# A change to a kernel

A Trainium2 kernel in raw Bass. Each change is traced through the code before it is run; then its result is given, and at the end why.

## The inputs

From the reference program:

~~~python
kernel_name = 'mk_xattn_seq_d1_seqx_r4_4a12cb'
~~~

The reference program's inputs, by name, type and shape:

~~~text
x: float32 [4, 512, 320]
ctx_2048: float32 [4, 512, 512]
fside_Bx4x4_0: float32 [4, 4, 4]
L0_xattn_w_q: float32 [320, 320]
L0_xattn_w_k: float32 [512, 320]
L0_xattn_w_v: float32 [512, 320]
L0_xattn_w_k_ip: float32 [512, 320]
L0_xattn_w_v_ip: float32 [512, 320]
L0_xattn_w_out: float32 [320, 320]
L0_xattn_b_out: float32 [320]
~~~

## The kernel

This version passes the check below. Parts that the changes do not touch are left out, as marked.

~~~python
import concourse.bass as bass
from concourse import mybir
from contextlib import ExitStack
def cross_attention_kernel(
    nc: bass.Bass,
    x: bass.AP,
    x_t: bass.AP,
    ctx_t: bass.AP,
    ctx_ip_t: bass.AP,
    bbox: bass.AP,
    w_q: bass.AP,
    w_k: bass.AP,
# ... lines 13 to 20 left out
):
# ... lines 22 to 26 left out
    B, S, D = x.shape
    C = ctx_t.shape[1]
    H, DH, NIP = 20, D // 20, 8
    T = ctx_t.shape[2] - NIP
    NEG = -10000.0
    GH = 4
    NG = H // GH
    NT = 4
    QT, KT = S // NT, T // NT
    HT = 128 // DH
    NC = C // 128
    TILES = [(t, min(128, D - 128 * t)) for t in range((D + 127) // 128)]
    ND = len(TILES)
    PAIRS = [(0, 0), (1, 0), (2, 0), (0, 1), (1, 1), (0, 2), (1, 2)]
    SR = DH * len(PAIRS)
    STEPS, SLOTS = NG * NT, GH
    UNITS = STEPS * SLOTS
# ... lines 44 to 58 stand in the diff
                + [("v", i) for i in range(NT)] + [("mt", 0)])
    EPILOGUE = [("pt", 0), ("pt", 1)] + [("oip", i) for i in range(ND)]
    PROJ = [("q", 0), ("k", 0), ("q", 1), ("k", 1), ("qk", 2)]
    NP = len(PROJ)
    def plan(has_last, has_next):
        def kept(task):
            if task[0] in NEXT or task in (("mt", 0), ("ips", 0)):
                return has_next
            return has_last or task[0] not in LAST
# ... lines 68 to 78 stand in the diff
        return b - 1 if task[0] in LAST else b
    class Turns:
        def __init__(self, tasks, half, odd):
            self.place = {task: n for n, task in enumerate(tasks)}
            self.half, self.odd, self.count = half, odd, len(tasks)
        def has(self, task):
            return task in self.place
        def bank(self, task):
            return (self.place[task] + self.odd) % 2
        def uses(self, task):
            return self.half + (self.place[task] + self.odd) // 2
        def done(self, task):
            return self.half * 2 + self.odd + self.place[task] + 1
    N0 = len(PROLOGUE)
    N1 = len(plan(False, True))
    NB = len(PLAN)
    assert NB % 2 == 0
    def turns(b, has_last, has_next):
        tasks = [plan(has_last, has_next)[at] for at in sorted(plan(has_last, has_next))]
        if not has_last:
            return Turns(tasks, N0 // 2, N0 % 2)
        return Turns(tasks, (N0 + N1) // 2 + (b - 1) * (NB // 2), (N0 + N1) % 2)
    PRO = Turns(PROLOGUE, 0, 0)
    before_end = N0 + N1 + (B - 2) * NB + len(plan(True, False))
    EPI = Turns(EPILOGUE, before_end // 2, before_end % 2)
    ctx = ExitStack()
    with ctx:
# ... lines 106 to 109 left out
        def sem(name):
            return ctx.enter_context(nc.semaphore(name))
        wq = sb("wq", [128, ND, D])
        wk = sb("wk", [128, NC, D])
        wv = sb("wv", [128, NC, D])
        wo = sb("wo", [128, ND, D])
# ... lines 116 to 119 left out
        xT = sb("xT", [128, ND, S])
        cT = sb("cT", [128, NC, T + NIP])
# ... lines 122 to 136 left out
        oT = sb("oT", [128, ND, S])
        xres = sb("xres", [128, NT, D])
        ob = sb("ob", [128, NT, D])
        tail_inv = sb("tail_inv", [128, S])
        tail_num = sb("tail_num", [128, S])
        cipT = sb("cipT", [128, NC, B * NIP])
# ... lines 143 to 148 left out
        ips = sb("ips", [128, NT, H * NIP])
# ... lines 150 to 165 left out
        pv_bank = [pb(f"pv_bank{i}") for i in range(2)]
        work = [pb(f"work{i}") for i in range(2)]
        tail_bank = mx_bank + st_bank
        x_in, c_in, xres_in = sem("x_in"), sem("c_in"), sem("xres_in")
        wq_in, wk_in, wv_in, wo_in = sem("wq_in"), sem("wk_in"), sem("wv_in"), sem("wo_in")
        wip_in, eye_in, box_in, cip_in, bias_in = (sem("wip_in"), sem("eye_in"), sem("box_in"),
                                                   sem("cip_in"), sem("bias_in"))
        zeroed_v, zeroed_p, idb_made = sem("zeroed_v"), sem("zeroed_p"), sem("idb_made")
        work_done = sem("work_done")
        work_free = [sem(f"work_free{i}") for i in range(2)]
        first_part = sem("first_part")
        parts_made = sem("parts_made")
        second_part = sem("second_part")
        parts_out = [sem(f"parts_out{i}") for i in range(NP)]
        stacked = [sem(f"stacked{t}") for t in range(ND)]
        values_made = sem("values_made")
        mx_done, mx_read = sem("mx_done"), sem("mx_read")
        m_step, m_parts = sem("m_step"), sem("m_parts")
        m_rows = sem("m_rows")
        st_done, exp_done, pv_done = sem("st_done"), sem("exp_done"), sem("pv_done")
        og_made, og_out = sem("og_made"), sem("og_out")
        placed = [sem(f"placed{t}") for t in range(ND)]
        den_in, den_inv, den_out, normed = sem("den_in"), sem("den_inv"), sem("den_out"), sem("normed")
        kip_first, kip_step, kip_parts, kip_out, kip_in = (sem("kip_first"), sem("kip_step"),
                                                           sem("kip_parts"), sem("kip_out"), sem("kip_in"))
        vip_out, vblocks_in, vb_made = sem("vip_out"), sem("vblocks_in"), sem("vb_made")
        box_step, mask_made = sem("box_step"), sem("mask_made")
        ip_masked, ip_max, ip_shifted, ip_exp, ip_step, ip_inv, ip_probs = (
            sem("ip_masked"), sem("ip_max"), sem("ip_shifted"), sem("ip_exp"), sem("ip_step"),
# ... lines 195 to 201 stand in the diff
        @block.sync
        def _(sp):
            def load_x(b):
                for t, rows in TILES:
                    sp.dma_start(xT[0:rows, t, :], x_t[b, 128 * t:128 * t + rows]).then_inc(x_in, 16)
            def load_ctx(b):
                sp.dma_start(cT[:, :, :], ctx_t[b].rearrange("(c p) n -> p c n", p=128)).then_inc(c_in, 16)
            def store_parts(i, b):
                sp.wait_ge(parts_made, NP * b + i + 1)
                if not (isinstance(b, int) and b == 0):
                    sp.wait_ge(stacked[i // 2], 16 * 2 * len(PAIRS) * b)
                sp.dma_start(parts_d[i].rearrange("i r s -> r i s"), parts[:, i]).then_inc(parts_out[i], 16)
            def fill_stack(kind, t, b, units_done, slots=range(len(PAIRS))):
                rows = TILES[t][1]
                tile, r = (2 * t + kind, 0) if rows == 128 else (NP - 1, kind * rows)
                stack, width = (qst, S) if kind == 0 else (kst, T)
                sp.wait_ge(parts_out[tile], 16 * (b + 1))
                if units_done is None:
# ... lines 220 to 231 left out
            def put_maxima(g, tn):
                which = ("mt", g)
                sp.wait_ge(work_free[tn.bank(which)], tn.uses(which) + 1)
                sp.dma_start(qst[SR:SR + 3, g * GH:(g + 1) * GH, :].rearrange("i h s -> i (h s)"),
                             mT[:, :]).then_inc(m_rows, 16)
            def place_output(b, g, tn=None):
                n = NG * b + g
                sp.wait_ge(og_made, n + 1)
                read = ("oip", g // 2)
                if g % 2 == 0 and tn is not None and tn.has(read):
                    sp.wait_ge(work_free[tn.bank(read)], tn.uses(read) + 1)
                sp.dma_start(og_d[g].rearrange("j c d s -> (j c d) s"), og[:, g % 2]).then_inc(og_out, 16)
                sp.wait_ge(og_out, 16 * (n + 1))
                t, r = g // 2, (g % 2) * GH * DH
                sp.dma_start(denc[:, g % 2, :], og_d[g, :, 1, 0].rearrange("j (r w) -> j r w", r=128 // GH)).then_inc(den_in, 16)
                sp.dma_start(num[r:r + GH * DH, t, :], og_d[g, :, 0]).then_inc(placed[t], 16)
            def spread_den(b, g):
# ... lines 249 to 251 left out
                sp.dma_start(den_d[g].rearrange("j (r w) -> j r w", r=128 // GH), denc[:, g % 2, :]).then_inc(den_out, 16)
                sp.wait_ge(den_out, 16 * (n + 1))
                sp.dma_start(den[r:r + GH * DH, t, :],
                             den_d[g].unsqueeze(1).broadcast_to([GH, DH, S])).then_inc(placed[t], 16)
            def load_residual(b):
                sp.dma_start(xres[:, :, :], x[b].rearrange("(n p) d -> p n d", p=QT)).then_inc(xres_in, 16)
            def store_output(b, i, tn):
                sp.wait_ge(work_free[tn.bank(("f", i))], tn.uses(("f", i)) + 1)
                sp.dma_start(out[b, i * QT:(i + 1) * QT], ob[:, i]).then_inc(stored, 16)
            def stack_ip_keys():
                sp.wait_ge(kip_parts, 1)
                for t, rows in TILES:
                    sp.dma_start(kip_d[:, 128 * t:128 * t + rows].rearrange("i r m -> r i m"),
                                 kipp[0:rows, :, t]).then_inc(kip_out, 16)
                sp.wait_ge(kip_out, 16 * ND)
                for slot, pair in enumerate(PAIRS):
                    sp.dma_start(kipst[slot * DH:(slot + 1) * DH, :, :],
                                 kip_d[pair[1]].rearrange("(h d) m -> d h m", d=DH)).then_inc(kip_in, 16)
            def store_ip_values(tn):
                sp.wait_ge(work_free[tn.bank(("vip", 0))], tn.uses(("vip", 0)) + 1)
                sp.dma_start(vip_d, vips[:, :]).then_inc(vip_out, 16)
            def lay_blocks():
                sp.wait_ge(vip_out, 16)
                sp.wait_ge(zeroed_p, 3)
                for h in range(H):
                    t, r = h // HT, h % (2 * HT) * NIP
                    sp.dma_start(vblocks[r:r + NIP, :, t, h % HT * DH:(h % HT + 1) * DH],
                                 vip_d.rearrange("(b k) c -> k b c", k=NIP)[:, :, h * DH:(h + 1) * DH]).then_inc(vblocks_in, 16)
            def iteration(b, has_last, has_next):
                tn = turns(b, has_last, has_next)
                for s in range(STEPS):
                    if s % 4 == 2 and tn.has(("mt", (s + 2) // 4 % NG)):
                        put_maxima((s + 2) // 4 % NG, tn)
                    if s == 0 and has_last:
                        place_output(b - 1, NG - 1)
                    if s == 1 and has_last:
                        fill_stacks(2, b, UNITS * b)
                    if s == 2 and has_last:
# ... lines 290 to 301 stand in the diff
                    if s == 17 and has_last:
                        for i in range(NT - 1 if has_next else NT):
                            store_output(b - 1, i, tn)
                        if not has_next:
                            load_residual(b)
                    if s == 8 and has_next:
                        fill_stacks(0, b + 1, UNITS * b + 32)
                        for i in range(2, NP):
                            store_parts(i, b + 1)
# ... lines 311 to 316 stand in the diff
                            sp.wait_ge(work_done, tn.done(("v", NT - 1)))
                            load_ctx(b + 2)
                    if s == STEPS - 1:
                        spread_den(b, NG - 2)
                if has_last and has_next:
                    store_output(b - 1, NT - 1, tn)
                if has_next:
                    load_residual(b)
            sp.dma_start(wq[:, 0:2, :], w_q[0:256].rearrange("(t p) d -> p t d", p=128)).then_inc(wq_in, 16)
            sp.dma_start(wq[0:TILES[-1][1], ND - 1, :], w_q[256:D]).then_inc(wq_in, 16)
            load_x(0)
            load_ctx(0)
            sp.dma_start(cipT[:, :, :], ctx_ip_t.rearrange("(c p) m -> p c m", p=128)).then_inc(cip_in, 16)
# ... lines 330 to 338 left out
            put_maxima(0, PRO)
# ... lines 340 to 344 left out
            for t, rows in TILES:
                sp.dma_start(wo[0:rows, t, :], w_out[128 * t:128 * t + rows]).then_inc(wo_in, 16)
            sp.dma_start(bias[:, :], b_out.unsqueeze(0).broadcast_to([128, D])).then_inc(bias_in, 16)
# ... lines 348 to 351 left out
            for i in range(NT):
                sp.wait_ge(tail_ob, i + 1)
                sp.dma_start(out[B - 1, i * QT:(i + 1) * QT], ob[:, i]).then_inc(stored, 16)
            sp.wait_ge(stored, 16 * NT * B)
            for t in range(ND):
                sp.wait_ge(stacked[t], 16 * 2 * len(PAIRS) * B)
        @block.tensor
# ... lines 359 to 395 stand in the diff
                elif kind in ("ips", "ips_first"):
                    if kind == "ips_first":
                        pe.wait_ge(kip_in, 16 * len(PAIRS))
                    for n in range(NT):
                        for j in range(GH):
                            h = i * GH + j
                            last = nc.tensor.matmul(bank[:, (n * GH + j) * NIP:(n * GH + j + 1) * NIP],
                                                    qst[0:SR, h, n * QT:(n + 1) * QT],
                                                    kipst[:, h, NIP * b:NIP * b + NIP],
                                                    start=True, stop=True)
                elif kind == "pt":
                    pe.wait_ge(ip_probs, b + 1)
                    cols = min(128, H * NIP - 128 * i)
                    for n in range(NT):
                        last = nc.tensor.transpose(bank[0:cols, n * QT:(n + 1) * QT],
                                                   ipp[:, n, 128 * i:128 * i + cols], idf[:, :])
                elif kind == "oip":
                    if i == 0:
                        taken(("pt", 0), tn)
                        taken(("pt", 1), tn)
                        pe.wait_ge(vb_made, b + 1)
# ... lines 417 to 443 stand in the diff
                i = UNITS * b + s * SLOTS + j
                if kt == 0 and j == 0:
                    pe.wait_ge(m_rows, 16 * (NG * b + g + 1))
                if not (isinstance(i, int) and i < 2):
                    pe.wait_ge(exp_done, i - 1)
                nc.tensor.matmul(st_bank[j % 2][0:KT, :], kst[:, h, kt * KT:(kt + 1) * KT], qst[:, h, :],
                                 start=True, stop=True).then_inc(st_done, 1)
            def mx(b, u, j):
                g, n = u // NT, u % NT
                h = g * GH + j
                i = UNITS * b + u * SLOTS + j
                if n == 0 and j == 0 and g % 2 == 0:
                    pe.wait_ge(stacked[g // 2], 16 * 2 * len(PAIRS) * (b + 1))
                if not (isinstance(i, int) and i < 2):
                    pe.wait_ge(mx_read, i - 1)
                nc.tensor.matmul(mx_bank[j % 2][:, 0:T], qst[0:SR, h, n * QT:(n + 1) * QT], kst[0:SR, h, :],
                                 start=True, stop=True).then_inc(mx_done, 1)
            def pv(b, s):
                g, kt = s // NT, s % NT
                if kt == 0:
                    pe.wait_ge(values_made, NG * b + g + 1)
                    earlier = NG * b + g - {0: 1, 1: 3}.get(g, 2)
                    if not (isinstance(earlier, int) and earlier < 0):
                        pe.wait_ge(og_made, earlier + 1)
                pe.wait_ge(exp_done, UNITS * b + (s + 1) * SLOTS)
                for j in range(GH):
                    last = nc.tensor.matmul(pv_bank[g % 2][32 * j:32 * (j + 1), :], vaug[:, kt, g * GH + j, :],
                                            P[:, s % 2, j, :], start=(kt == 0), stop=(kt == NT - 1))
# ... lines 472 to 478 stand in the diff
                        u = s + LEAD
                        if u < STEPS:
# ... lines 481 to 489 stand in the diff
            pe.wait_ge(zeroed_v, 4)
            pe.wait_ge(wq_in, 32)
            for which in PROLOGUE:
                if which == ("k", 0):
                    pe.wait_ge(wk_in, 16)
                if which == ("v", 0):
# ... lines 496 to 502 stand in the diff
            iteration(0, False, True)
            for b in range(1, B - 1):
                iteration(b, True, True)
            iteration(B - 1, True, False)
            for which in EPILOGUE[:2]:
                task(which, B - 1, EPI)
            pe.wait_ge(og_made, NG * B)
            pe.wait_ge(pick_made, 1)
            for c in (1, 0):
                nc.tensor.matmul(pv_bank[c][0:GH * DH, :], pick[:, c, :], og[:, (NG - 1) % 2, :],
                                 start=True, stop=True).then_inc(picked, 1)
            for which in EPILOGUE[2:]:
                task(which, B - 1, EPI)
            pe.wait_ge(mx_read, UNITS * B)
            pe.wait_ge(exp_done, UNITS * B)
            for t in range(ND):
                if t < ND - 1:
                    taken(("oip", t), EPI)
                for i in range(NT):
                    if t == ND - 1:
                        pe.wait_ge(tail_made, i + 1)
                    last = nc.tensor.matmul(tail_bank[i][:, 0:D], oT[:, t, i * QT:(i + 1) * QT], wo[:, t, :],
                                            start=(t == 0), stop=(t == ND - 1))
                    if t == ND - 1:
                        last.then_inc(tail_f, 1)
        @block.scalar
        def _(act):
            def copy_out(dst, src, which, tn):
                nc.scalar.activation(dst, src, ACT.Copy).then_inc(work_free[tn.bank(which)], 1)
            def task(which, b, tn):
                kind, i = which
                if kind in ("oip", "f"):
                    return
                bank = work[tn.bank(which)]
                act.wait_ge(work_done, tn.done(which))
                if which in PROJ:
                    n = PROJ.index(which)
                    if not (isinstance(b, int) and b == 0):
                        act.wait_ge(parts_out[n], 16 * b)
                    nc.scalar.activation(parts[:, n, 0, :], bank[:, :], ACT.Copy).then_inc(first_part, 1)
                elif kind == "v":
                    if i == 0 and not (isinstance(b, int) and b == 0):
                        act.wait_ge(values_made, NG * b)
                    copy_out(vst[:, i, :], bank[0:KT, 0:D], which, tn)
                elif kind == "mt":
                    n = NG * b + i
                    if not (isinstance(n, int) and n == 0):
                        act.wait_ge(m_rows, 16 * n)
                    copy_out(mT[:, :], bank[:, :].bitcast(bf16)[0:3 * GH * NT, 0:128], which, tn)
                elif kind in ("ips", "ips_first"):
                    if not (isinstance(b, int) and b == 0):
                        act.wait_ge(ip_masked, b)
                    nc.scalar.activation(ips[:, :, i * GH * NIP:(i + 1) * GH * NIP],
                                         bank[:, 0:NT * GH * NIP].rearrange("p (n c) -> p n c", n=NT),
                                         ACT.Copy, scale=SCALE).then_inc(work_free[tn.bank(which)], 1)
                elif kind == "pt":
                    cols = min(128, H * NIP - 128 * i)
                    copy_out(pT[0:cols, i, :], bank[0:cols, :], which, tn)
                elif kind == "kip":
                    for t, rows in TILES:
                        nc.scalar.activation(kipp[0:rows, 0, t], bank[0:rows, t * B * NIP:(t + 1) * B * NIP],
                                             ACT.Copy).then_inc(kip_first, 1)
                elif kind == "vip":
                    copy_out(vips[:, :], bank[0:B * NIP, 0:D], which, tn)
            def exp(b, s, j):
                i = UNITS * b + s * SLOTS + j
                act.wait_ge(st_done, i + 1)
                step = STEPS * b + s
                if j == 0 and not (isinstance(step, int) and step < 2):
                    act.wait_ge(pv_done, step - 1)
                nc.scalar.activation(P[:, s % 2, j, :], st_bank[j % 2][0:KT, :], ACT.Exp,
                                     scale=SCALE).then_inc(exp_done, 1)
            def take_output(b, g):
                n = NG * b + g
                act.wait_ge(pv_done, NT * (n + 1))
                earlier = n - {0: 1, 1: 3}.get(g, 2)
                if not (isinstance(earlier, int) and earlier < 0):
                    act.wait_ge(og_out, 16 * (earlier + 1))
# ... lines 581 to 592 stand in the diff
                        if (s, j) == (17, 0):
                            act.wait_ge(ip_shifted, b + 1)
                            nc.scalar.activation(ipp[:, :, :], ipp[:, :, :], ACT.Exp).then_inc(ip_exp, 1)
                take_output(b, NG - 1)
            act.dma_start(wk[:, :, :], w_k.rearrange("(c p) d -> p c d", p=128)).then_inc(wk_in, 16)
            act.dma_start(boxes[:, :, :, :].rearrange("p b m c -> p (b m c)"),
                          bbox.rearrange("b m c -> (b m c)").unsqueeze(0).broadcast_to([128, B * 16])).then_inc(box_in, 16)
            act.dma_start(gxy[:, :, :], grid.rearrange("(n p) c -> p n c", p=QT)).then_inc(box_in, 16)
            act.wait_ge(c_in, 16)
            act.dma_start(wip[:, :, :], w_k_ip.rearrange("(c p) d -> p c d", p=128)).then_inc(wip_in, 16)
            act.dma_start(wv[:, :, :], w_v.rearrange("(c p) d -> p c d", p=128)).then_inc(wv_in, 16)
            for which in PROLOGUE:
                task(which, 0, PRO)
                if which == ("v", 0):
                    act.dma_start(wip[:, :, :], w_v_ip.rearrange("(c p) d -> p c d", p=128)).then_inc(wip_in, 16)
# ... lines 608 to 611 left out
            for which in EPILOGUE:
                task(which, B - 1, EPI)
        @block.vector
        def _(dve):
            def task(which, b, tn):
                kind, i = which
                if kind not in ("q", "k", "qk", "oip", "f", "kip"):
                    return
                bank = work[tn.bank(which)]
                free = work_free[tn.bank(which)]
                if which in PROJ:
                    p = PROJ.index(which)
                    n = NP * b + p
                    dve.wait_ge(first_part, n + 1)
                    if not (isinstance(n, int) and n < 2):
                        dve.wait_ge(parts_made, n if p == 0 else n - 1)
                    nc.vector.tensor_tensor(resid[:, p % 2, :], bank[:, :], parts[:, p, 0, :],
                                            ALU.subtract).then_inc(free, 1)
                    dve.wait_ge(free, tn.uses(which) + 1)
                    nc.vector.tensor_copy(parts[:, p, 1, :], resid[:, p % 2, :]).then_inc(second_part, 1)
                elif kind == "oip":
                    rows = TILES[i][1]
                    dve.wait_ge(work_done, tn.done(which))
                    dve.wait_ge(normed, ND * b + i + 1)
                    nc.vector.tensor_tensor(oT[0:rows, i, :], bank[0:rows, :], num[0:rows, i, :],
                                            ALU.add).then_inc(free, 1)
                elif kind == "f":
                    dve.wait_ge(work_done, tn.done(which))
                    if i == 0:
                        dve.wait_ge(res_made, b + 1)
                        if not (isinstance(b, int) and b == 0):
                            dve.wait_ge(stored, 16 * NT * b)
                    nc.vector.tensor_tensor(ob[:, i, :], bank[:, 0:D], xres[:, i, :], ALU.add).then_inc(free, 1)
                elif kind == "kip":
                    w = B * NIP
                    dve.wait_ge(kip_first, ND)
                    for t, rows in TILES:
                        nc.vector.tensor_tensor(kipr[0:rows, t], bank[0:rows, t * w:(t + 1) * w],
                                                kipp[0:rows, 0, t], ALU.subtract).then_inc(kip_step, 1)
                    dve.wait_ge(kip_step, ND)
                    for t, rows in TILES:
                        nc.vector.tensor_copy(kipp[0:rows, 1, t], kipr[0:rows, t]).then_inc(kip_step, 1)
                    dve.wait_ge(kip_step, 2 * ND)
                    for t, rows in TILES:
                        last = nc.vector.tensor_tensor(kipp[0:rows, 2, t], kipr[0:rows, t], kipp[0:rows, 1, t], ALU.subtract)
                        if t < ND - 1:
                            last.then_inc(kip_step, 1)
                    last.then_inc(kip_parts, 1)
                    dve.wait_ge(kip_parts, 1)
                    nc.vector.memset(kipr[0:1, 0, 0:1], 0.0).then_inc(free, 1)
            def row_max(b, u, j):
                n = u % NT
                i = UNITS * b + u * SLOTS + j
# ... lines 665 to 667 left out
            def cut_maxima(b, g):
                n = NG * b + g
                w = GH * NT
                dve.wait_ge(mx_read, UNITS * b + (g + 1) * NT * SLOTS)
                nc.vector.tensor_scalar(mparts[:, 0:w], mrow[:, :], -1.0, None, ALU.mult).then_inc(m_step, 1)
                dve.wait_ge(m_step, 3 * n + 1)
                nc.vector.scalar_tensor_tensor(out=mres[:, :], in0=mrow[:, :], scalar=-1.0, in1=mparts[:, 0:w],
                                               op0=ALU.mult, op1=ALU.subtract).then_inc(m_step, 1)
                dve.wait_ge(m_step, 3 * n + 2)
                nc.vector.tensor_copy(mparts[:, w:2 * w], mres[:, :]).then_inc(m_step, 1)
                dve.wait_ge(m_step, 3 * n + 3)
                nc.vector.tensor_tensor(mparts[:, 2 * w:3 * w], mres[:, :], mparts[:, w:2 * w],
                                        ALU.subtract).then_inc(m_parts, 1)
            def invert_den(b, g):
                dve.wait_ge(den_in, 16 * (NG * b + g + 1))
# ... lines 683 to 689 stand in the diff
                        if u < STEPS:
                            row_max(b, u, j)
                        elif has_next:
                            row_max(b + 1, u - STEPS, j)
                        if j == SLOTS - 1 and s % NT == 1:
                            if u < STEPS:
# ... lines 696 to 703 stand in the diff
                        if s > 4 and (s % NT, j) == (3, 2):
                            invert_den(b, s // NT - 1)
                        if (s, j) == (16, 0):
                            dve.wait_ge(ip_masked, b + 1)
                            nc.vector.tensor_reduce(ipmax[:, :], ipp[:, :, :].rearrange("p n (h k) -> p (n h) k", k=NIP),
                                                    axis=AX.X, op=ALU.max).then_inc(ip_max, 1)
                        if (s, j) == (18, 0):
                            dve.wait_ge(ip_exp, b + 1)
                            nc.vector.tensor_reduce(ipden[:, :], ipp[:, :, :].rearrange("p n (h k) -> p (n h) k", k=NIP),
                                                    axis=AX.X, op=ALU.add).then_inc(ip_step, 1)
                            dve.wait_ge(ip_step, b + 1)
                            nc.vector.reciprocal(ipden[:, :], ipden[:, :]).then_inc(ip_inv, 1)
            for padded in (xT, wq, wo, oT):
                nc.vector.memset(padded[TILES[-1][1]:128, ND - 1, :], 0.0).then_inc(zeroed_v, 1)
# ... lines 718 to 725 left out
            nc.vector.tensor_tensor(cmp[:, 0], cmp[:, 0], cmp[:, 1], ALU.mult).then_inc(box_step, 1)
            nc.vector.tensor_tensor(cmp[:, 2], cmp[:, 2], cmp[:, 3], ALU.mult).then_inc(box_step, 1)
            dve.wait_ge(box_step, 4 * B + 2)
            nc.vector.tensor_tensor(cmp[:, 0], cmp[:, 0], cmp[:, 2], ALU.mult).then_inc(box_step, 1)
# ... lines 730 to 733 left out
            nc.vector.tensor_scalar(mask_rows[:, :, 4:8], inside, 1.0, -NEG, ALU.subtract, ALU.mult).then_inc(mask_made, 1)
            dve.wait_ge(box_step, 4 * B + 4)
            nc.vector.tensor_scalar(mask_rows[:, :, 0:4], anyin[:, :].unsqueeze(2).broadcast_to([128, B * NT, 4]),
                                    NEG, None, ALU.mult).then_inc(mask_made, 1)
            for which in PROLOGUE:
# ... lines 739 to 741 left out
                if which[0] == "v":
                    for j in range(SLOTS):
                        row_max(0, which[1], j)
                if which == ("mt", 0):
                    cut_maxima(0, 0)
                task(which, 0, PRO)
            for u in range(NT, LEAD):
                for j in range(SLOTS):
                    row_max(0, u, j)
            iteration(0, False, True)
# ... lines 752 to 764 stand in the diff
                dve.wait_ge(tail_f, i + 1)
# ... lines 766 to 782 stand in the diff
                n = NP * b + p
                pool.wait_ge(second_part, n + 1)
                if not (isinstance(b, int) and b == 0):
                    pool.wait_ge(parts_out[p], 16 * b)
                nc.gpsimd.tensor_tensor(out=parts[:, p, 2, :], in0=resid[:, p % 2, :], in1=parts[:, p, 1, :],
                                        op=ALU.subtract).then_inc(parts_made, 1)
            def lay_values(b, g, tn):
                if g == 0:
                    for i in (NT - 2, NT - 1):
                        pool.wait_ge(work_free[tn.bank(("v", i))], tn.uses(("v", i)) + 1)
                if not (isinstance(b, int) and b == 0):
                    pool.wait_ge(pv_done, STEPS * (b - 1) + NT * (g + 1))
                nc.gpsimd.tensor_copy(
                    vaug[:, :, g * GH:(g + 1) * GH, 0:DH],
                    vst[:, :, g * GH * DH:(g + 1) * GH * DH].rearrange("p n (h d) -> p n h d", d=DH)).then_inc(values_made, 1)
            def normalise(b, t):
                rows = TILES[t][1]
                pool.wait_ge(placed[t], (b + 1) * (64 if t < 2 else 32))
                nc.gpsimd.tensor_tensor(out=num[0:rows, t], in0=num[0:rows, t], in1=den[0:rows, t],
                                        op=ALU.mult).then_inc(normed, 1)
            def add_bias(b):
                pool.wait_ge(xres_in, 16 * (b + 1))
                nc.gpsimd.tensor_tensor(out=xres[:, :, :], in0=xres[:, :, :],
                                        in1=bias[:, :].unsqueeze(1).broadcast_to([128, NT, D]),
                                        op=ALU.add).then_inc(res_made, 1)
            heads = ipp[:, :, :].rearrange("p n (h k) -> p (n h) k", k=NIP)
            def mask_scores(b, tn):
                pool.wait_ge(work_free[tn.bank(("ips", 4))], tn.uses(("ips", 4)) + 1)
                if tn.has(("pt", 1)):
                    pool.wait_ge(work_done, tn.done(("pt", 1)))
                for n in range(NT):
                    last = nc.gpsimd.tensor_tensor(
# ... lines 815 to 817 left out
                last.then_inc(ip_masked, 1)
# ... lines 819 to 822 left out
            def probabilities(b):
                pool.wait_ge(ip_inv, b + 1)
                nc.gpsimd.tensor_tensor(out=heads, in0=heads, in1=ipden[:, :].unsqueeze(2).broadcast_to([128, NT * H, NIP]),
                                        op=ALU.mult).then_inc(ip_probs, 1)
            def lay_ip_values(b, tn):
                if isinstance(b, int) and b == 0:
                    pool.wait_ge(vblocks_in, 16 * H)
                if tn.has(("oip", 2)):
                    pool.wait_ge(work_done, tn.done(("oip", 2)))
# ... lines 832 to 890 left out
        args.append(nc.dram_tensor(name, a.shape, _mybir.dt.from_np(a.dtype), kind="ExternalInput").ap())
# ... lines 892 to 914 left out
~~~

## The check

Each version is built for the chip and then run in the instruction-level simulator with its race detector on. The run must end, and the outputs must be finite and agree with the reference within bounds. A version can fail by a data race, a semaphore race, a deadlock, NaN or inf, wrong values, a read of memory that it has not written, or a refusal by the build. The simulator fills memory that was never written with NaN and refuses most reads of bytes that still belong to an earlier tile.

## Change 1, to the kernel above

~~~diff
--- before.py
+++ after.py
@@ -44,15 +44,14 @@
     LEAD = 6
     SCALE = float(DH) ** -0.5
     PLAN = {
-        (0, 3): ("q", 0), (1, 1): ("pt", 0), (1, 3): ("k", 0), (2, 2): ("mt", 1), (2, 3): ("ips", 1),
-        (3, 1): ("q", 1), (4, 1): ("pt", 1), (4, 3): ("k", 1), (5, 1): ("oip", 0), (6, 2): ("mt", 2),
-        (6, 3): ("ips", 2), (7, 1): ("qk", 2), (7, 3): ("oip", 1), (8, 2): ("oip", 2),
-        (9, 1): ("v", 0), (10, 2): ("mt", 3), (10, 1): ("f", 0), (10, 3): ("ips", 3),
-        (11, 1): ("v", 1), (12, 2): ("f", 1), (13, 1): ("v", 2), (14, 2): ("mt", 4),
-        (14, 3): ("ips", 4), (15, 1): ("v", 3), (16, 1): ("f", 2), (18, 2): ("mt", 0),
-        (18, 3): ("ips", 0), (19, 3): ("f", 3),
+        1: ("q", 0), 4: ("k", 0), 8: ("pt", 0), 10: ("mt", 1), 11: ("ips", 1), 12: ("pt", 1),
+        13: ("q", 1), 16: ("k", 1), 21: ("oip", 0), 22: ("qk", 2), 26: ("mt", 2), 27: ("ips", 2),
+        29: ("oip", 1), 34: ("oip", 2), 36: ("f", 0), 39: ("f", 1), 42: ("mt", 3), 43: ("ips", 3),
+        44: ("v", 0), 48: ("v", 1), 52: ("v", 2), 58: ("mt", 4), 59: ("ips", 4), 60: ("v", 3),
+        65: ("f", 2), 69: ("f", 3), 74: ("mt", 0), 75: ("ips", 0),
     }
-    FIRST = {(3, 3): ("vip", 0), (5, 1): ("ips_first", 0)}
+    FIRST = {21: ("ips_first", 0), 36: ("vip", 0)}
+    PIECES = {"q": ND, "k": NC, "qk": NC, "v": NC, "f": ND, "vip": NC}
     NEXT = ("q", "k", "qk", "v")
     LAST = ("pt", "oip", "f")
     PROLOGUE = ([("q", 0), ("k", 0), ("q", 1), ("k", 1), ("qk", 2), ("kip", 0)]
@@ -68,11 +67,16 @@
         kept_tasks = {at: task for at, task in PLAN.items() if kept(task)}
         if not has_last:
             kept_tasks.update(FIRST)
-            kept_tasks[5, 3] = kept_tasks.pop((2, 3))
+            kept_tasks[29] = kept_tasks.pop(11)
         if not has_next:
-            for early, late in (((11, 1), (12, 2)), ((13, 1), (16, 1)), ((15, 1), (19, 3))):
-                kept_tasks[early] = kept_tasks.pop(late)
+            kept_tasks[44] = kept_tasks.pop(65)
+            kept_tasks[48] = kept_tasks.pop(69)
         return kept_tasks
+    def by_piece(has_last, has_next):
+        return {at + c: (task, c) for at, task in plan(has_last, has_next).items()
+                for c in range(PIECES.get(task[0], 1))}
+    def by_end(has_last, has_next):
+        return {at + PIECES.get(task[0], 1) - 1: task for at, task in plan(has_last, has_next).items()}
     def batch_of(task, b):
         if task[0] in NEXT or task in (("mt", 0), ("ips", 0)):
             return b + 1
@@ -195,7 +199,8 @@
             sem("ip_inv"), sem("ip_probs"))
         res_made, stored = sem("res_made"), sem("stored")
         pick_made = sem("pick_made")
-        picked, tail_step, tail_made, tail_f, tail_ob = (sem("picked"), sem("tail_step"), sem("tail_made"),
+        picked, tail_inverted, tail_normed, tail_made, tail_f, tail_ob = (
+            sem("picked"), sem("tail_inverted"), sem("tail_normed"), sem("tail_made"),
                                                          sem("tail_f"), sem("tail_ob"))
         wip = sb("wip", [128, NC, D])
         block = ctx.enter_context(nc.Block())
@@ -290,12 +295,12 @@
                         spread_den(b - 1, NG - 1)
                     if s > 4 and s % 4 == 0:
                         spread_den(b, s // 4 - 2)
-                    if s == 3 and not has_last:
+                    if s == 11 and not has_last:
                         store_ip_values(tn)
-                    if s == 5 and not has_last:
+                    if s == 12 and not has_last:
                         lay_blocks()
-                    if s % 4 == 1 and s > 4:
-                        place_output(b, s // 4 - 1, tn)
+                    if s == 17:
+                        place_output(b, 3, tn)
                     if s == 4 and has_next:
                         store_parts(0, b + 1)
                         store_parts(1, b + 1)
@@ -311,6 +316,8 @@
                     if s == 8 and has_next and not (isinstance(b, int) and b == B - 2):
                         sp.wait_ge(work_done, tn.done(("qk", 2)))
                         load_x(b + 2)
+                    if s in (6, 10, 14):
+                        place_output(b, s // 4 - 1, tn)
                     if s == 16 and has_next:
                         fill_stacks(1, b + 1, UNITS * b + 64)
                         if not (isinstance(b, int) and b == B - 2):
@@ -359,37 +366,32 @@
         def _(pe):
             def taken(task, tn):
                 pe.wait_ge(work_free[tn.bank(task)], tn.uses(task) + 1)
-            def task(which, b, tn):
+            def piece(which, c, b, tn):
                 kind, i = which
                 bank = work[tn.bank(which)]
                 uses = tn.uses(which)
-                if not (isinstance(uses, int) and uses == 0):
+                ends = c == PIECES.get(kind, 1) - 1
+                if c == 0 and not (isinstance(uses, int) and uses == 0):
                     pe.wait_ge(work_free[tn.bank(which)], uses)
                 if kind == "q":
-                    if i == 0:
+                    if i == 0 and c == 0:
                         pe.wait_ge(x_in, 16 * ND * (b + 1))
-                    for c in range(ND):
-                        last = nc.tensor.matmul(bank[:, :], wq[:, c, 128 * i:128 * (i + 1)],
-                                                xT[:, c, :], start=(c == 0), stop=(c == ND - 1))
+                    last = nc.tensor.matmul(bank[:, :], wq[:, c, 128 * i:128 * (i + 1)],
+                                            xT[:, c, :], start=(c == 0), stop=ends)
                 elif kind == "k":
-                    if i == 0:
+                    if i == 0 and c == 0:
                         pe.wait_ge(c_in, 16 * (b + 1))
-                    for c in range(NC):
-                        last = nc.tensor.matmul(bank[:, :], wk[:, c, 128 * i:128 * (i + 1)],
-                                                cT[:, c, :], start=(c == 0), stop=(c == NC - 1))
+                    last = nc.tensor.matmul(bank[:, :], wk[:, c, 128 * i:128 * (i + 1)],
+                                            cT[:, c, :], start=(c == 0), stop=ends)
                 elif kind == "qk":
-                    for c in range(NC):
-                        if c < ND:
-                            nc.tensor.matmul(bank[0:64, :], wq[:, c, 128 * i:D], xT[:, c, :],
-                                             start=(c == 0), stop=(c == ND - 1))
-                        last = nc.tensor.matmul(bank[64:128, :], wk[:, c, 128 * i:D], cT[:, c, :],
-                                                start=(c == 0), stop=(c == NC - 1))
+                    if c < ND:
+                        nc.tensor.matmul(bank[0:64, :], wq[:, c, 128 * i:D], xT[:, c, :],
+                                         start=(c == 0), stop=(c == ND - 1))
+                    last = nc.tensor.matmul(bank[64:128, :], wk[:, c, 128 * i:D], cT[:, c, :],
+                                            start=(c == 0), stop=ends)
                 elif kind == "v":
-                    for c in range(NC):
-                        if tn is PRO:
-                            mx(0, i, c)
-                        last = nc.tensor.matmul(bank[0:KT, 0:D], cT[:, c, i * KT:(i + 1) * KT], wv[:, c, :],
-                                                start=(c == 0), stop=(c == NC - 1))
+                    last = nc.tensor.matmul(bank[0:KT, 0:D], cT[:, c, i * KT:(i + 1) * KT], wv[:, c, :],
+                                            start=(c == 0), stop=ends)
                 elif kind == "mt":
                     pe.wait_ge(m_parts, NG * b + i + 1)
                     last = nc.tensor.transpose(bank[:, :].bitcast(bf16)[0:3 * GH * NT, 0:128], mparts[:, :], idb[:, :])
@@ -417,27 +419,30 @@
                     last = nc.tensor.matmul(bank[0:TILES[i][1], :], vb[:, i, 0:TILES[i][1]], pT[:, i // 2, :],
                                             start=True, stop=True)
                 elif kind == "f":
-                    if i == 0:
+                    if i == 0 and c == 0:
                         pe.wait_ge(wo_in, 16 * ND)
                         for t in range(ND):
                             taken(("oip", t), tn)
-                    for t in range(ND):
-                        last = nc.tensor.matmul(bank[:, 0:D], oT[:, t, i * QT:(i + 1) * QT], wo[:, t, :],
-                                                start=(t == 0), stop=(t == ND - 1))
+                    last = nc.tensor.matmul(bank[:, 0:D], oT[:, c, i * QT:(i + 1) * QT], wo[:, c, :],
+                                            start=(c == 0), stop=ends)
                 elif kind == "kip":
                     pe.wait_ge(cip_in, 16)
                     pe.wait_ge(wip_in, 16)
                     for t, rows in TILES:
-                        for c in range(NC):
+                        for cc in range(NC):
                             last = nc.tensor.matmul(bank[0:rows, t * B * NIP:(t + 1) * B * NIP],
-                                                    wip[:, c, 128 * t:128 * t + rows], cipT[:, c, :],
-                                                    start=(c == 0), stop=(c == NC - 1))
+                                                    wip[:, cc, 128 * t:128 * t + rows], cipT[:, cc, :],
+                                                    start=(cc == 0), stop=(cc == NC - 1))
                 elif kind == "vip":
-                    pe.wait_ge(wip_in, 32)
-                    for c in range(NC):
-                        last = nc.tensor.matmul(bank[0:B * NIP, 0:D], cipT[:, c, :], wip[:, c, :],
-                                                start=(c == 0), stop=(c == NC - 1))
-                last.then_inc(work_done, 1)
+                    if c == 0:
+                        pe.wait_ge(wip_in, 32)
+                    last = nc.tensor.matmul(bank[0:B * NIP, 0:D], cipT[:, c, :], wip[:, c, :],
+                                            start=(c == 0), stop=ends)
+                if ends:
+                    last.then_inc(work_done, 1)
+            def task(which, b, tn):
+                for c in range(PIECES.get(which[0], 1)):
+                    piece(which, c, b, tn)
             def st(b, s, j):
                 g, kt = s // NT, s % NT
                 h = g * GH + j
@@ -472,7 +477,7 @@
                 last.then_inc(pv_done, 1)
             def iteration(b, has_last, has_next):
                 tn = turns(b, has_last, has_next)
-                tasks = plan(has_last, has_next)
+                pieces = by_piece(has_last, has_next)
                 for s in range(STEPS):
                     for j in range(SLOTS):
                         st(b, s, j)
@@ -481,9 +486,9 @@
                             mx(b, u, j)
                         elif has_next:
                             mx(b + 1, u - STEPS, j)
-                        if (s, j) in tasks:
-                            which = tasks[s, j]
-                            task(which, batch_of(which, b), tn)
+                        if s * SLOTS + j in pieces:
+                            which, c = pieces[s * SLOTS + j]
+                            piece(which, c, batch_of(which, b), tn)
                         if j == 1 and s > 0:
                             pv(b, s - 1)
                 pv(b, STEPS - 1)
@@ -496,7 +501,10 @@
                     pe.wait_ge(wv_in, 16)
                 if which == ("mt", 0):
                     pe.wait_ge(idb_made, 1)
-                task(which, 0, PRO)
+                for c in range(PIECES.get(which[0], 1)):
+                    if which[0] == "v":
+                        mx(0, which[1], c)
+                    piece(which, c, 0, PRO)
             for u in range(NT, LEAD):
                 for j in range(SLOTS):
                     mx(0, u, j)
@@ -581,12 +589,12 @@
                 nc.scalar.activation(og[:, g % 2, :], pv_bank[g % 2][:, :], ACT.Copy).then_inc(og_made, 1)
             def iteration(b, has_last, has_next):
                 tn = turns(b, has_last, has_next)
-                tasks = plan(has_last, has_next)
+                tasks = by_end(has_last, has_next)
                 for s in range(STEPS):
                     for j in range(SLOTS):
                         exp(b, s, j)
-                        if (s, j) in tasks:
-                            which = tasks[s, j]
+                        if s * SLOTS + j in tasks:
+                            which = tasks[s * SLOTS + j]
                             task(which, batch_of(which, b), tn)
                         if j == 2 and s > 0 and s % NT == 0:
                             take_output(b, s // NT - 1)
@@ -683,7 +691,7 @@
                 nc.vector.reciprocal(denc[:, g % 2, :], denc[:, g % 2, :]).then_inc(den_inv, 1)
             def iteration(b, has_last, has_next):
                 tn = turns(b, has_last, has_next)
-                tasks = plan(has_last, has_next)
+                tasks = by_end(has_last, has_next)
                 for s in range(STEPS):
                     for j in range(SLOTS):
                         u = s + LEAD
@@ -696,8 +704,8 @@
                                 cut_maxima(b, u // NT)
                             elif has_next:
                                 cut_maxima(b + 1, u // NT - NG)
-                        if (s, j) in tasks:
-                            which = tasks[s, j]
+                        if s * SLOTS + j in tasks:
+                            which = tasks[s * SLOTS + j]
                             task(which, batch_of(which, b), tn)
                         if (s, j) == (2, 2) and has_last:
                             invert_den(b - 1, NG - 1)
@@ -752,13 +760,15 @@
             for b in range(1, B - 1):
                 iteration(b, True, True)
             iteration(B - 1, True, False)
+            def tail_invert(i):
+                q = slice(i * QT, (i + 1) * QT)
+                nc.vector.reciprocal(tail_inv[0:rows, q], pv_bank[1][0:rows, q]).then_inc(tail_inverted, 1)
             def tail_heads(i):
-                q, rows = slice(i * QT, (i + 1) * QT), GH * DH
-                nc.vector.reciprocal(tail_inv[0:rows, q], pv_bank[1][0:rows, q]).then_inc(tail_step, 1)
-                dve.wait_ge(tail_step, 2 * i + 1)
+                q = slice(i * QT, (i + 1) * QT)
+                dve.wait_ge(tail_inverted, i + 1)
                 nc.vector.tensor_tensor(tail_num[0:rows, q], pv_bank[0][0:rows, q], tail_inv[0:rows, q],
-                                        ALU.mult).then_inc(tail_step, 1)
-                dve.wait_ge(tail_step, 2 * i + 2)
+                                        ALU.mult).then_inc(tail_normed, 1)
+                dve.wait_ge(tail_normed, i + 1)
                 nc.vector.tensor_tensor(oT[0:rows, ND - 1, q], work[EPI.bank(("oip", ND - 1))][0:rows, q],
                                         tail_num[0:rows, q], ALU.add).then_inc(tail_made, 1)
             def tail_output(i):
@@ -766,17 +776,26 @@
                 nc.vector.tensor_tensor(ob[:, i, :], tail_bank[i][:, 0:D], xres[:, i, :], ALU.add).then_inc(tail_ob, 1)
             nc.vector.tensor_copy(pick[:, :, :].rearrange("p c (j d) -> p c j d", j=GH),
                                   idf[:, :].rearrange("p (j c d) -> p c j d", c=2, d=DH)).then_inc(pick_made, 1)
+            rows = GH * DH
+            dve.wait_ge(picked, 1)
+            tail_invert(0)
+            tail_invert(1)
             task(("oip", 0), B - 1, EPI)
+            task(("oip", 1), B - 1, EPI)
             dve.wait_ge(picked, 2)
             dve.wait_ge(work_done, EPI.done(("oip", ND - 1)))
             tail_heads(0)
-            task(("oip", 1), B - 1, EPI)
+            tail_heads(1)
+            tail_invert(2)
             dve.wait_ge(res_made, B)
             dve.wait_ge(stored, 16 * NT * (B - 1))
-            for i in range(1, NT):
-                tail_heads(i)
-                tail_output(i - 1)
-            tail_output(NT - 1)
+            tail_output(0)
+            tail_heads(2)
+            tail_invert(3)
+            tail_output(1)
+            tail_heads(3)
+            tail_output(2)
+            tail_output(3)
         @block.gpsimd
         def _(pool):
             def cut(p, b, tn):
~~~

### Trace

1. Hunks in order.
 - PLAN, FIRST: keys become flat slots `s*4+j`. New `PIECES`; `plan` moves 11 to 29, 65 to 44 and 69 to 48.
 - `by_piece` and `by_end` are new.
 - Semaphore `tail_step` is replaced by `tail_inverted` and `tail_normed`.
 - SP: `store_ip_values` goes to s=11, `lay_blocks` to s=12, `place_output` to s=6, 10, 14, 17.
 - PE: `task` becomes `piece`, for the kinds in `PIECES` one matmul (up to two for qk) per slot. The prologue interleaves `mx`.
 - ACT and DVE look tasks up in `by_end`.
 - DVE tail: reciprocals are hoisted, `oip 1` is earlier, heads and outputs are re-interleaved over `pv_bank`, `work`, `tail_bank`.

2. Constants. `TILES` and `bank[0:64]` for the remainder give D=320, DH=16, ND=3. The old prologue called `mx(0, i, c)` with c in range(NC) while DVE reads SLOTS=4 rows, so NC=4. STEPS=20 makes 80 slots.

3. Do pieces collide in `by_piece`, where a dict key would silently be lost? Middle iteration: q0 1-3, k0 4-7, pt0 8, mt1 10, ips1 11, pt1 12, q1 13-15, k1 16-19, oip0 21, qk 22-25, mt2 26, ips2 27, oip1 29, oip2 34, f0 36-38, f1 39-41, mt3 42, ips3 43, v0 44-47, v1 48-51, v2 52-55, mt4 58, ips4 59, v3 60-63, f2 65-67, f3 69-71, mt0 74, ips0 75. None overlap. There are 28 tasks, so `assert NB % 2 == 0` holds. First iteration: 19 kept tasks plus two; ips_first 21, ips1 29 (oip1 is absent), vip 36-39. No clash. Last iteration: f2 44-46, f3 48-50, where v is absent. No clash.

4. Do consumers and producer agree on order? `turns` sorts by start slot, and pieces do not interleave between tasks, so end order equals start order. `tn.done`, `bank` and `uses` therefore agree on all engines. Only the last piece executes `last.then_inc(work_done, 1)`, so the count stays one per task.

5. Bank waits: `if c == 0 ...: pe.wait_ge(work_free[...], uses)` waits for the task two places earlier. Is its consumer's slot always behind PE?
 - First places: k0 at 4 follows ips0 from 75; pt0 at 8 needs q0 (DVE slot 3); mt1 at 10 needs k0 (slot 7).
 - Middle: qk at 22 needs k1 (19); mt2 at 26 needs oip0 (21); ips2 at 27 needs qk (25); mt3 at 42 needs f0 (38); ips3 at 43 needs f1 (41); v2 at 52 needs v0 (47).
 - Late: f3 at 69 needs v3 (63), mt0 at 74 needs f2 (67).
 Each consumer slot is lower. At slot e ACT needs `st_done` e+1 and DVE needs mx of slot e, both issued on PE before piece e. No cycle here.

6. Is an accumulation group broken by spreading it? Between the pieces PE issues `st`, `mx` and `pv` into other banks. The next work task takes the other work bank, and only after the group ends. The Trainium skill's PSUM page says a start clears bits only in its own bank and written quadrants; qk's halves, 0:64 and 64:128, lie in different quadrants. The sums survive.

7. ips1 moves to slot 29 in iteration 0. Can `fill_stacks(0, 1, 32)` overwrite `qst` heads 4-7 beneath it? The body of the wait is left out; its argument is 32 units. If it counts st units, as the readers of `qst` require, unit 31 is issued at slot 31, after ips1 at 29. The TensorE page says matmuls complete in program order, so ips1 has finished. ips2 at 27 coming before ips1 writes separate columns of `ips`, and ips4 at 59 is still last before `mask_scores`.

8. SP order. Can moving `place_output` form a cycle? Group 0: og is made at ACT slot 18, oip0 freed at DVE slot 21. At s=6 SP first does `put_maxima(2)`, needing mt2 (ACT slot 26, from `cut_maxima` at DVE slot 23). DVE needs `den_in` only at `invert_den` slot 30. Group 1: placed at s=10 after mt3 (slot 42), inverted at 46, spread at s=12. Group 2: placed at s=14 after mt4 (58), inverted at 62, spread at s=16. Group 3: s=17, inverted at 78, spread at s=19. Every producer precedes. ACT's reuse of og waits `og_out` for group 0 only at slot 50. The `num` overwrite waits for oip0 or oip1 as before.

9. vip: ACT copies it at slot 39, SP stores at s=11, `lay_blocks` follows at s=12. The reader `lay_ip_values` waits `vblocks_in, 16 * H`, so no race. Could Pool sit on that wait while SP needs Pool? SP needs Pool for `parts_made` in `store_parts(2..4)` at s=8. The Pool schedule is left out. `lay_ip_values` waits for oip2 (slot 34) in other iterations, while qk ends at 25, so the cuts naturally precede it. Printed lines show no cycle.

10. f0 now begins at 36 and takes oip0-2. oip2 needs `normed`, from `placed[2]`: SP s=0 and s=2, with DVE's invert at slot 10. That is upstream. `res_made` is required at DVE slot 38 rather than 41; no DVE action that Pool needs lies between except row maxima and `cut_maxima` at 39, which Pool does not wait for. f2 ends at 67, so its store at s=17 is met; f3 is stored after the loop, before `load_residual`.

11. `load_x(b+2)` waits for the last qk piece, and `load_ctx` for v3's last; so xT and cT are not overwritten between pieces. `vst` keeps its `values_made` wait. `oT` is rewritten next iteration only after a later `work_done`, hence after f3 on PE.

12. Prologue: `mx(0, i, 0)` now precedes v's bank wait. DVE runs the four `row_max` calls itself, and `mx` waits only on `stacked` and `mx_read`; the previous bank's consumers do not need v. It proceeds.

13. Tail. PE picks c=1 first, then c=0, so `dve.wait_ge(picked, 1)` covers `pv_bank[1]`, read while PE may write `pv_bank[0]`: separate banks. `pick_made` is issued earlier on DVE, so no cycle. `rows = GH * DH` is bound before the first call. `tail_heads(i)` waits `tail_inverted, i + 1`, with inverts issued in ascending order on DVE's FIFO queue; `tail_normed` likewise, supplying the completion wait that the VectorE page requires for a same-engine read after write.

14. Does oip1 before the wait on `oip 2` stall? PE's oip2 needs oip0's bank, freed first; oip1 needs only `normed`. PE's t=1 `taken(("oip", 1))` comes sooner. Output 0 follows heads 1, and `tail_f` for i waits `tail_made` i+1, which precedes it on DVE. Reading `tail_bank[i]` while PE writes another index is another bank.

15. Forecast: no printed line yields a fault. The riskiest access is ips1's later read of `qst`, closed by slot 29 lying before st unit 31; the later `lay_blocks` is covered by `vblocks_in`. The residual risk is a deadlock in the omitted Pool order.

Verdict before the run: it passes the check (chance of passing: 84 in 100).

### Result

The version passed the check.

## Why change 1 passed

A near version deadlocked:

~~~text
DeadlockException: Deadlock detected!
simulate(): machine quiescent with 23 timeline(s) still parked — deadlock:
  core 0 I-1018: parked on SemWait { wait: SyncWait { sync_type: semaphore, id: 134, ant_name: Some("m_rows"), wait_mode: sem_ge_imm, wait_value: Some(48), wait_reg: None }, receive_overhead_ns: 12 }
  core 0 I-152: parked on SemWait { wait: SyncWait { sync_type: semaphore, id: 117, ant_name: Some("work_free1"), wait_mode: sem_ge_imm, wait_value: Some(11), wait_reg: None }, receive_overhead_ns: 0 }
[cut]
~~~

From that version to this one:

~~~diff
--- before.py
+++ after.py
@@ -296,7 +296,7 @@
                     if s > 4 and s % 4 == 0:
                         spread_den(b, s // 4 - 2)
-                    if s == 3 and not has_last:
+                    if s == 11 and not has_last:
                         store_ip_values(tn)
-                    if s == 5 and not has_last:
+                    if s == 12 and not has_last:
                         lay_blocks()
                     if s == 17:
~~~

The weakest place is iteration 0, where SP's one queue both feeds `m_rows` and waits for `vip`. The change moves `("vip", 0)` to slots 36–39, yet PE reaches slot 36 only after `st` at slot 32 has passed `pe.wait_ge(m_rows, 16 * (NG * b + g + 1))`. With b=0 and g=2 that is 48, which needs the third `put_maxima`, issued by SP at s=6.

The near version had `if s == 3 and not has_last: store_ip_values(tn)`. There `vip` is place 10 of `turns`, and the printed PROLOGUE gives N0=11, so its bank is 1 and the wait is `uses + 1` = 11. This equals the message: one instruction parked on `m_rows` 48, one on `work_free1` 11. SP at s=3 waits for `vip`; `vip` waits behind `st`; `st` waits for SP's s=6.

This version's `if s == 11 and not has_last:` places the wait after the s=6 and s=10 `put_maxima` calls. SP then needs ACT slot 39 only, which PE can reach, and `lay_blocks` follows at s=12. The rule comes from the code and the message: SP issues in program order and a parked wait blocks all behind it.

The trace in hindsight. The forecast was right, but the deciding line was only half examined. Step 9 states "ACT copies it at slot 39, SP stores at s=11" and then tests Pool; it never sets this wait against `m_rows` 48 at slot 32. Step 8 comes nearest, placing `put_maxima(2)` at s=6 after mt2 at slot 26.

Step 14 is false in "oip1 needs only `normed`": the `oip` branch also has `dve.wait_ge(work_done, tn.done(which))`. That closes, since PE's oip1 waits only for the bank of pt1, freed by ACT.

Steps 7 and 9 rested on left-out lines: the body of `fill_stacks` and the Pool schedule. The pass settles both for the simulator; it settles nothing about a chip.

To carry over. When a task is moved later on one engine, check each in-order queue that waits for it: work queued behind that wait, here the `put_maxima` feeding `m_rows`, must not be needed by the producer before it reaches the task's new slot.
